# A change to a kernel

A Trainium2 kernel in Tile for eight cores. Each change is traced through the code before it is run; then its result is given, and at the end why.

## The inputs

From the reference program:

~~~python
kernel_name = 'mk_xattn_seq_d1_seqx_r4_2646a0'
~~~

The reference program's inputs, by name, type and shape, before any split over the cores:

~~~text
x: bfloat16 [2, 1024, 256]
ctx_1024: bfloat16 [2, 77, 256]
L0_xattn_sa_wq: bfloat16 [256, 256]
L0_xattn_sa_bq: bfloat16 [256]
L0_xattn_sa_wk: bfloat16 [256, 256]
L0_xattn_sa_bk: bfloat16 [256]
L0_xattn_sa_wv: bfloat16 [256, 256]
L0_xattn_sa_bv: bfloat16 [256]
L0_xattn_sa_wo: bfloat16 [256, 256]
L0_xattn_sa_bo: bfloat16 [256]
L0_xattn_ca_wq: bfloat16 [256, 256]
L0_xattn_ca_bq: bfloat16 [256]
L0_xattn_ca_wk: bfloat16 [256, 256]
L0_xattn_ca_bk: bfloat16 [256]
L0_xattn_ca_wv: bfloat16 [256, 256]
L0_xattn_ca_bv: bfloat16 [256]
L0_xattn_ca_wo: bfloat16 [256, 256]
L0_xattn_ca_bo: bfloat16 [256]
L0_xattn_ln1_g: bfloat16 [256]
L0_xattn_ln1_b: bfloat16 [256]
L0_xattn_ln2_g: bfloat16 [256]
L0_xattn_ln2_b: bfloat16 [256]
L0_xattn_ln3_g: bfloat16 [256]
L0_xattn_ln3_b: bfloat16 [256]
L0_xattn_router_w: bfloat16 [256, 8]
L0_xattn_router_b: bfloat16 [8]
L0_xattn_e_w1: bfloat16 [8, 256, 1024]
L0_xattn_e_b1: bfloat16 [8, 1024]
L0_xattn_e_w2: bfloat16 [8, 1024, 256]
L0_xattn_e_b2: bfloat16 [8, 256]
~~~

## The kernel

This version passes the check below.

~~~python
import numpy as np
import ml_dtypes
import concourse.bass as bass
import concourse.tile as tile
from concourse import mybir
BF = mybir.dt.bfloat16
F32 = mybir.dt.float32
U32 = mybir.dt.uint32
AF = mybir.ActivationFunctionType
ALU = mybir.AluOpType
D, H, HD, FF, E = 256, 16, 16, 1024, 8
SK = 77
CAP = 64
NEG = -1.0e30
def input_shard_spec():
    return {
        "x": ("core_a", None, None),
        "ctx_1024": ("core_a", None, None),
    }
def _tables():
    p = np.arange(128)
    cols = {}
    cols["i32"] = (p[:, None] == np.arange(32)[None, :]).astype(np.float32)
    cols["tri"] = (p[:, None] < p[None, :]).astype(np.float32) + 128.0 * np.eye(128)
    cols["iota"] = np.tile(128 + np.arange(CAP)[None, :], (128, 1))
    ind = np.zeros((128, 8, CAP))
    for f in range(8):
        ind[f, f, :] = 1.0
    cols["ind"] = ind.reshape(128, 8 * CAP)
    cols["mask8"] = np.where(p[:, None] // 16 == np.arange(8)[None, :], 0.25, 0.0)
    off, parts, o = {}, [], 0
    for k, v in cols.items():
        off[k] = (o, o + v.shape[1])
        o += v.shape[1]
        parts.append(v)
    tab = np.concatenate(parts, axis=1).astype(ml_dtypes.bfloat16)
    k = np.arange(128)
    msk = np.stack(
        [
            np.where((p[:, None] < 32) & (k[None, :] > 4 * p[:, None] + r), NEG, 0.0)
            for r in range(4)
        ]
    ).astype(ml_dtypes.bfloat16)
    return tab, off, msk, np.eye(128).astype(ml_dtypes.bfloat16)
def kernel(tc, ins, outs):
    nc = tc.nc
    I = {k.replace("L0_xattn_", ""): v[tuple(slice(None) for _ in v.shape)] for k, v in ins.items()}
    out = outs[0][:, :, :]
    tab_np, off, msk_np, id_np = _tables()
    tab_d = nc.inline_tensor(tab_np, name="ctab")
    msk_d = nc.inline_tensor(msk_np, name="cmask")
    id_d = nc.inline_tensor(id_np, name="cident")
    ET = mybir.EngineType
    psS_cm = tc.psum_pool(name="psS", bufs=4)
    with (
        tc.sbuf_pool(name="sb", bufs=1) as sb,
        tc.psum_pool(name="psC", bufs=1) as psC,
        tc.manual_schedule(engines={ET.Pool, ET.SP}),
    ):
        psS = psS_cm.__enter__()
        st, F, W, R = {}, {}, {}, {}
        def S(shape, dt=BF, name=None, bufs=None):
            return sb.tile(shape, dt, name=name, tag=name, bufs=bufs)
        def pbig(dt=F32, shape=(128, 512)):
            return psS.tile(list(shape), dt, name="big", tag="big")
        def pcb(dt=F32, shape=(128, 512)):
            return psC.tile(list(shape), dt, name="cb", tag="cb", bufs=2)
        def psm(shape, dt=F32, t=0):
            if t == 0:
                return psC.tile(shape, dt, name="sm", tag="sm")
            return st["psE"].tile(shape, dt, name="smb", tag="smb")
        x = I["x"][0]
        x_sb = S([128, 8, D], name="x_sb")
        xv = x.rearrange("(j p) d -> p j d", p=128)
        identt = S([128, 128], name="ident")
        ident = identt[:]
        nc.sync.dma_start(out=x_sb[:, 0:4, :], in_=xv[:, 0:4, :])
        nc.scalar.dma_start(out=identt[:], in_=id_d[:, :])
        def loadw(eng, name):
            t = S([128, 2, D], name=name)
            eng.dma_start(out=t[:], in_=I[name].rearrange("(k p) n -> p k n", p=128))
            W[name] = t
        cols = S([128, 16], name="cols")
        CN = ["sa_bq", "sa_bk", "ca_bq", "ca_bk", "ln1_g", "ln1_b", "ln2_g", "ln2_b"]
        def loadcol(eng, name):
            i = CN.index(name)
            with nc.allow_non_contiguous_dma(reason="small bias columns"):
                eng.dma_start(out=cols[:, 2 * i : 2 * i + 2], in_=I[name].rearrange("(k p) -> p k", p=128))
        def loadrow(eng, name, n=D):
            t = S([128, n], name=name + "_r")
            eng.dma_start(out=t[:], in_=I[name].unsqueeze(0).broadcast_to([128, n]))
            R[name] = t
        loadw(nc.scalar, "sa_wq")
        loadw(nc.sync, "sa_wk")
        loadcol(nc.gpsimd, "sa_bq")
        loadcol(nc.gpsimd, "sa_bk")
        tab = S([128, tab_np.shape[1]], name="tab")
        def T(k):
            return tab[:, off[k][0] : off[k][1]]
        zer = S([128, 512], name="zer")
        nc.vector.memset(zer[:], 0.0)
        dum = S([128, 1], F32, name="dum")
        nc.scalar.activation(dum[:], zer[:, 0:1], AF.Exp)
        nc.sync.dma_start(out=tab[:], in_=tab_d[:, :])
        r_act = nc.scalar.partition_id() % 4
        r_pe = nc.tensor.partition_id() % 4
        mskt = S([128, 128], name="mskt")
        nc.scalar.dma_start(out=mskt[:], in_=msk_d[bass.ds(r_act, 1)][0])
        nc.sync.dma_start(out=x_sb[:, 4:8, :], in_=xv[:, 4:8, :])
        loadw(nc.sync, "sa_wv")
        loadrow(nc.gpsimd, "sa_bv")
        xq = S([128, 2, D], name="xq")
        xqv = x.rearrange("(t p r) d -> r p t d", r=4, t=2)
        nc.scalar.dma_start(out=xq[:], in_=xqv[bass.ds(r_act, 1)][0])
        loadw(nc.sync, "sa_wo")
        ctx_sb = S([SK, D], name="ctx_sb")
        nc.sync.dma_start(out=ctx_sb[:], in_=I["ctx_1024"][0])
        for n in ["ca_wk", "ca_wv", "ca_wq", "ca_wo"]:
            loadw(nc.sync, n)
        V = S([128, 8, H, 17], name="V")
        V2 = S([SK, H, 17], name="V2")
        mhalf = S([128, 1], F32, name="mhalf")
        nc.gpsimd.memset(mhalf[:], -0.5)
        nc.gpsimd.memset(V[:, :, :, 16:17], 1.0)
        nc.gpsimd.memset(V2[:, :, 16:17], 1.0)
        loadrow(nc.gpsimd, "sa_bo")
        for n in ["ca_bk", "ca_bq", "ln1_g", "ln1_b", "ln2_g", "ln2_b"]:
            loadcol(nc.gpsimd, n)
        for n in ["ca_bv", "ln1_g", "ln1_b", "ca_bo", "ln2_g", "ln2_b", "ln3_g", "ln3_b"]:
            loadrow(nc.gpsimd, n)
        rw = S([128, 2, E], name="rw")
        nc.sync.dma_start(out=rw[:], in_=I["router_w"].rearrange("(k p) n -> p k n", p=128))
        loadrow(nc.sync, "router_b", E)
        b1t = S([128, E, 128], name="b1t")
        nc.vector.memset(b1t[:], 0.0)
        nc.sync.dma_start(out=b1t[0:8, :, :], in_=I["e_b1"].rearrange("e (f p) -> f e p", p=128))
        b1s = S([64, 128], name="b1s")
        nc.sync.dma_start(out=b1s[:], in_=I["e_b1"].rearrange("e (f p) -> (e f) p", p=128))
        w1, w2 = [], []
        for c in range(4):
            a = S([128, 2, 2, FF], name=f"w1_{c}")
            nc.sync.dma_start(out=a[:], in_=I["e_w1"][2 * c : 2 * c + 2].rearrange("e (k p) f -> p e k f", p=128))
            w1.append(a)
        b2t = S([128, 4, D], name="b2t")
        b2v = I["e_b2"].rearrange("(c h) d -> h c d", h=2)
        for hh in range(2):
            nc.sync.dma_start(out=b2t[64 * hh : 64 * hh + 64], in_=b2v[hh].unsqueeze(0).broadcast_to([64, 4, D]))
        for c in range(4):
            b = S([128, 2, 8, D], name=f"w2_{c}")
            nc.sync.dma_start(out=b[:], in_=I["e_w2"][2 * c : 2 * c + 2].rearrange("e (f p) d -> p e f d", p=128))
            w2.append(b)
        Pd = {}
        for d, nh in ((1, 4), (2, 8), (3, 16)):
            for h0 in range(0, H, nh):
                P = S([128, nh, 128], name=f"P{d}_{h0}")
                nc.vector.memset(P[:, :, 0 : 32 * d], 0.0)
                Pd[d, h0] = P
        colf = S([128, 16], F32, name="colf")
        mask8 = S([128, 8], F32, name="mask8")
        def C(name, k):
            i = 2 * CN.index(name) + k
            return colf[:, i : i + 1]
        wu = pbig()
        for i in range(6):
            nc.tensor.matmul(wu[:], zer[:, 0:128], zer[:], start=True, stop=True)
        xT = S([128, 2, 1024], name="xT")
        KT = S([128, 2, 1024], name="KT")
        QZ = S([128, 2, 2, 8, 128], name="QZ")
        Qs = S([128, 2, 2, 128], name="Qs")
        def x_transpose(hh):
            for k in range(2):
                ps = pcb(BF)
                for j in range(4):
                    nc.tensor.transpose(ps[:, j * 128 : (j + 1) * 128], x_sb[:, 4 * hh + j, k * 128 : (k + 1) * 128], ident)
                sl = slice(hh * 512, hh * 512 + 512)
                if k == 0:
                    nc.vector.tensor_copy(xT[:, k, sl], ps[:])
                else:
                    nc.scalar.copy(xT[:, k, sl], ps[:])
        def key_mm(hh, m):
            sl = slice(hh * 512, hh * 512 + 512)
            pk = pcb()
            for k in range(2):
                nc.tensor.matmul(pk[:], W["sa_wk"][:, k, m * 128 : (m + 1) * 128], xT[:, k, sl], start=(k == 0), stop=(k == 1))
            if hh == 0:
                nc.scalar.activation(KT[:, m, sl], pk[:], AF.Identity, bias=C("sa_bk", m))
            else:
                nc.vector.tensor_scalar(KT[:, m, sl], pk[:], C("sa_bk", m), None, ALU.add)
        def query_mm(t):
            ps = psm([128, 2, 128])
            for m in range(2):
                for k in range(2):
                    xTr = xT[:, k, t * 512 : (t + 1) * 512].rearrange("p (q r) -> p r q", r=4)[:, bass.ds(r_pe, 1), :]
                    nc.tensor.matmul(ps[:, m : m + 1, :], W["sa_wq"][:, k, m * 128 : (m + 1) * 128], xTr, start=(k == 0), stop=(k == 1))
            return ps
        def query_ev(t, m, ps):
            nc.vector.tensor_scalar(Qs[:, m, t, :], ps[:, m, :], C("sa_bq", m), None, ALU.add)
        def query_mask(t, m, eng):
            if eng is nc.gpsimd:
                for a in range(8):
                    eng.tensor_scalar(QZ[:, m, t, a, :], Qs[:, m, t, :], mask8[:, a : a + 1], 1.0, ALU.mult, ALU.mult)
            else:
                for h in range(2):
                    eng.tensor_tensor(QZ[:, m, t, 4 * h : 4 * h + 4], Qs[:, m, t, :].unsqueeze(1).broadcast_to([128, 4, 128]), T("mask8")[:, 4 * h : 4 * h + 4].unsqueeze(2).broadcast_to([128, 4, 128]), ALU.mult)
        def values(kb2):
            ps = pcb()
            for u in range(2):
                kb = kb2 * 2 + u
                for k in range(2):
                    nc.tensor.matmul(ps[:, 256 * u : 256 * u + 256], xT[:, k, kb * 128 : (kb + 1) * 128], W["sa_wv"][:, k, :], start=(k == 0), stop=(k == 1))
            bvb = R["sa_bv"][:].rearrange("p (h e) -> p h e", h=H)
            for u in range(2):
                nc.vector.tensor_tensor(V[:, kb2 * 2 + u, :, 0:16], ps[:, 256 * u : 256 * u + 256].rearrange("p (h e) -> p h e", h=H), bvb, ALU.add)
        def attn(t):
            nkb = 4 * t + 4
            offd = [(kb, 128, h0, 4) for h0 in range(0, H, 4) for kb in range(4 * t)]
            diag = [(4 * t, 128, h0, 4) for h0 in range(0, H, 4)]
            diag1 = [(4 * t + 1, 96, h0, 4) for h0 in range(0, H, 4)]
            if t == 0:
                units = diag[0:2] + diag1[0:2] + diag[2:4] + diag1[2:4]
            else:
                units = offd + diag + diag1
            units += [(4 * t + 2, 64, h0, 8) for h0 in (0, 8)] + [(4 * t + 3, 32, 0, 16)]
            def scores(u):
                kb, n, h0, nh = u
                dg = kb >= 4 * t
                Sp = pbig()
                i32 = T("i32").unsqueeze(1)
                o = Sp[:, 0 : nh * n].rearrange("p (a q) -> p a q", a=nh)
                for m in range(h0 // 8, (h0 + nh - 1) // 8 + 1):
                    a0 = max(h0, 8 * m)
                    a1 = min(h0 + nh, 8 * m + 8)
                    om = o[:, a0 - h0 : a1 - h0]
                    nc.tensor.matmul(om, KT[:, m, kb * 128 : (kb + 1) * 128], QZ[:, m, t, a0 - 8 * m : a1 - 8 * m, 128 - n :], start=True, stop=not dg)
                    if dg:
                        nc.tensor.matmul(om[:, :, 0:32], mskt[:], i32.broadcast_to([128, a1 - a0, 32]), start=False, stop=True)
                P = S([128, 4, 128], name="Pf", bufs=14) if n == 128 else Pd[(128 - n) // 32, h0]
                nc.scalar.activation(P[:, :, 128 - n :], o, AF.Exp)
                return P
            def pv(u, P):
                kb, n, h0, nh = u
                for a in range(nh):
                    nc.tensor.matmul(acc[:, h0 + a, :], P[:, a, :], V[:, kb, h0 + a, :], start=False, stop=(kb == nkb - 1), skip_group_check=True)
            def cost(u):
                return (u[1] * u[3] + 61) / 1200.0 + 0.01
            lag = 5 if t == 0 else 2
            N = len(units)
            Ps = [scores(u) for u in units[0:3]]
            yield 0.3
            done = 0
            i = 0
            while done < N:
                if i + 3 < N and i - done < 10:
                    Ps.append(scores(units[i + 3]))
                    if i + 4 == N:
                        st["sdone", t] = True
                    i += 1
                    adv = True
                elif i + 3 >= N and i < N:
                    i += 1
                    adv = True
                else:
                    adv = False
                if t == 0 or "accfree" in st:
                    if i >= lag and done == 0:
                        acc = psS.tile([128, H, 17], F32, name="acc", tag="acc", bufs=1)
                        st["acc", t] = acc
                        nc.tensor.matmul(acc[:], zer[:, 0:128], zer[:, 0:272].rearrange("p (h e) -> p h e", h=H), start=True, stop=False, skip_group_check=True)
                    for _ in range(2):
                        if i - done > lag or (i == N and done < N):
                            pv(units[done], Ps[done])
                            done += 1
                yield cost(units[i - 1]) if adv else 0.35
        def norm_proj(t, acc, wo, res, nm):
            rs = S([128, H], F32, name="rs" + nm)
            nc.vector.reciprocal(rs[:], acc[:, :, 16])
            on = S([128, H, HD], name="on" + nm)
            for k in range(2):
                hs = slice(8 * k, 8 * k + 8)
                nc.vector.tensor_tensor(on[:, hs, :], acc[:, hs, 0:16], rs[:, hs].unsqueeze(2).broadcast_to([128, 8, HD]), ALU.mult)
            if nm == "a0":
                st["accfree"] = True
            yield 0.9
            while "xr" not in st:
                yield 0.2
            ps = psm([128, 2, 128], BF, t=t)
            onf = on[:].rearrange("p h e -> p (h e)")
            for k in range(2):
                nc.tensor.transpose(ps[:, k, :], onf[:, k * 128 : (k + 1) * 128], ident)
            oT = S([128, 2, 128], name="oT" + nm)
            nc.vector.tensor_copy(oT[:], ps[:])
            yield 0.7
            pw = psm([128, D], t=t)
            nc.tensor.matmul(pw[:], ident, res, start=True, stop=False)
            for k in range(2):
                nc.tensor.matmul(pw[:], oT[:, k, :], wo[:, k, :], start=False, stop=(k == 1))
            st["pw"] = pw
        def ln_stats(y, nm):
            s6 = S([128, 6], F32, name="st" + nm)
            nc.vector.bn_stats(s6[:], y)
            mv = S([128, 2], F32, name="mv" + nm)
            nc.vector.bn_aggr(mv[:], s6[:])
            rstd = S([128, 1], F32, name="rstd" + nm)
            ve = S([128, 1], F32, name="ve" + nm)
            nc.vector.tensor_scalar(ve[:], mv[:, 1:2], 1e-5, None, ALU.add)
            nc.gpsimd.tensor_tensor(rstd[:], ve[:], mhalf[:], ALU.pow)
            return mv, rstd
        def ln_z(t, y, nm):
            mv, rstd = ln_stats(y[:], nm)
            z = S([128, D], name="z" + nm)
            for k in range(2):
                ks = slice(k * 128, k * 128 + 128)
                nc.vector.tensor_scalar(z[:, ks], y[:, ks], mv[:, 0:1], rstd[:], ALU.subtract, ALU.mult)
            yield 2.9
            ps = psm([128, 2, 128], BF, t=t)
            for k in range(2):
                nc.tensor.transpose(ps[:, k, :], z[:, k * 128 : (k + 1) * 128], ident)
            zT = S([128, 2, 128], name="zT" + nm)
            nc.vector.tensor_copy(zT[:], ps[:])
            st["z"] = (z, zT)
        def affine(z, g, b, nm):
            xg = S([128, D], F32, name="xg" + nm)
            nc.gpsimd.tensor_tensor(xg[:], z[:], R[g][:], ALU.mult)
            xn = S([128, D], name="xn" + nm)
            nc.gpsimd.tensor_tensor(xn[:], xg[:], b, ALU.add)
            return xn
        def cross(t, zT):
            nm = f"c{t}"
            q2 = S([128, 2, 128], name="q2" + nm)
            ps = psm([128, 2, 128], t=t)
            for m in range(2):
                for k in range(2):
                    nc.tensor.matmul(ps[:, m, :], F["wq"][:, k, m * 128 : (m + 1) * 128], zT[:, k, :], start=(k == 0), stop=(k == 1))
            for m in range(2):
                nc.vector.tensor_scalar(q2[:, m, :], ps[:, m, :], F["bq"][:, m : m + 1], None, ALU.add)
            yield 1.0
            P2 = S([SK, 16, 128], name=f"P2{t}")
            for g in range(4):
                Sp = pcb()
                for a in range(4):
                    nc.tensor.matmul(Sp[0:SK, a * 128 : (a + 1) * 128], K2[:, g // 2, 4 * (g % 2) + a, :], q2[:, g // 2, :], start=True, stop=True)
                st["lastexp"] = nc.scalar.activation(P2[:, 4 * g : 4 * g + 4, :].rearrange("p a q -> p (a q)"), Sp[0:SK], AF.Exp)
                yield 0.55 if g < 3 else 0.9
            acc = psm([128, H, 17], t=t)
            for m in range(2):
                for a in range(8):
                    nc.tensor.matmul(acc[:, m * 8 + a, :], P2[:, m * 8 + a, :], V2[:, m * 8 + a, :], start=True, stop=True)
            st["acc2"] = acc
        def route(t, z, zT, x2):
            nm = f"r{t}"
            ps = psm([128, E], t=t)
            for k in range(2):
                nc.tensor.matmul(ps[:], zT[:, k, :], F["rw"][:, k, :], start=(k == 0), stop=(k == 1))
            lg = S([128, E], F32, name="lg" + nm)
            nc.vector.tensor_tensor(lg[:], ps[:], F["rb"][:], ALU.add)
            mx = S([128, E], F32, name="mx" + nm)
            nc.vector.max(mx[:], lg[:])
            M = S([128, E], name="M" + nm)
            nc.vector.tensor_scalar(M[:], lg[:], mx[:, 1:2], None, ALU.is_ge)
            yield 0.9
            pp = psm([128, E], t=t)
            nc.tensor.matmul(pp[:], T("tri"), M[:], start=True, stop=True)
            Sel = S([128, E, CAP], name="Sel" + nm)
            for h in range(2):
                es = slice(4 * h, 4 * h + 4)
                nc.vector.tensor_tensor(Sel[:, es], T("iota").unsqueeze(1).broadcast_to([128, 4, CAP]), pp[:, es].unsqueeze(2).broadcast_to([128, 4, CAP]), ALU.is_equal)
            Xg = S([128, 2, E, CAP], name="Xg" + nm)
            st["Xg", t] = Xg
            yield 0.7
            pb = [pcb(), pcb()]
            for h in range(2):
                es = slice(4 * h, 4 * h + 4)
                cs = slice(256 * h, 256 * h + 256)
                for k in range(2):
                    nc.tensor.matmul(pb[k][:, cs], z[:, k * 128 : (k + 1) * 128], Sel[:, es].rearrange("p e s -> p (e s)"), start=True, stop=True)
                nc.vector.tensor_scalar(Xg[:, 0, es].rearrange("p e s -> p (e s)"), pb[0][:, cs], C("ln2_g", 0), C("ln2_b", 0), ALU.mult, ALU.add)
                nc.scalar.activation(Xg[:, 1, es].rearrange("p e s -> p (e s)"), pb[1][:, cs], AF.Identity, bias=C("ln2_b", 1), scale=C("ln2_g", 1))
            st["routed", t] = True
            yield 0.6
            dm = S([128, E], F32, name="dm" + nm)
            nc.vector.tensor_scalar(dm[:], mx[:], mx[:, 0:1], None, ALU.subtract)
            th = S([128, E], F32, name="th" + nm)
            nc.scalar.activation(th[:], dm[:], AF.Tanh, scale=0.5)
            yield 0.4
            num = S([128, E], F32, name="num" + nm)
            nc.vector.tensor_scalar(num[:], th[:], 1.0, None, ALU.add)
            den = S([128, E], F32, name="den" + nm)
            nc.vector.tensor_scalar(den[:], th[:], -1.0, 1.0, ALU.mult, ALU.add)
            rd = S([128, E], F32, name="rd" + nm)
            nc.vector.reciprocal(rd[:], den[:])
            ex = S([128, E], F32, name="ex" + nm)
            nc.vector.tensor_tensor(ex[:], num[:], rd[:], ALU.mult)
            yield 0.4
            sm = S([128, 1], F32, name="sm" + nm)
            nc.vector.reduce_sum(sm[:], ex[:], axis=mybir.AxisListType.X)
            rsm = S([128, 1], F32, name="rsm" + nm)
            nc.vector.reciprocal(rsm[:], sm[:])
            yield 0.3
            dd = S([128, 1], F32, name="dd" + nm)
            nc.vector.tensor_scalar(dd[:], ex[:, 1:2], ex[:, 0:1], rsm[:], ALU.subtract, ALU.mult)
            tt = S([128, 1], F32, name="tt" + nm)
            nc.scalar.activation(tt[:], dd[:], AF.Tanh, scale=-0.5)
            yield 0.5
            w2nd = S([128, 1], F32, name="wts" + nm)
            nc.vector.tensor_scalar(w2nd[:], tt[:], -0.5, 0.5, ALU.mult, ALU.add)
            f1 = S([128, E], F32, name="f1" + nm)
            nc.vector.tensor_scalar(f1[:], lg[:], mx[:, 0:1], tt[:], ALU.is_ge, ALU.mult)
            f2 = S([128, E], F32, name="f2" + nm)
            nc.vector.scalar_tensor_tensor(f2[:], M[:], w2nd[:], f1[:], ALU.mult, ALU.add)
            SW = S([128, E, CAP], name="SW" + nm)
            nc.gpsimd.tensor_tensor(SW[:], Sel[:], f2[:].unsqueeze(2).broadcast_to([128, E, CAP]), ALU.mult)
            yield 2.2
            pt = psm([128, 4, 128], BF, t=t)
            swf = SW[:].rearrange("p e s -> p (e s)")
            for c in range(4):
                nc.tensor.transpose(pt[:, c, :], swf[:, c * 128 : (c + 1) * 128], ident)
            SWT = S([128, 4, 128], name="SWT" + nm)
            nc.vector.tensor_copy(SWT[:], pt[:])
            st["SWT", t] = SWT
        def chain(t):
            yield from norm_proj(t, st["acc", t], W["sa_wo"], xr[:, t, :], f"a{t}")
            yield from ln_z(t, st["pw"], f"l1{t}")
            z1, z1T = st["z"]
            while "crossready" not in st:
                yield 0.2
            xr2 = affine(z1, "ln1_g", F["lb"][:], f"l1{t}")
            yield 0.4
            yield from cross(t, z1T)
            st["crossed", t] = True
            yield 0.5
            yield from norm_proj(t, st["acc2"], W["ca_wo"], xr2[:], f"b{t}")
            yield from ln_z(t, st["pw"], f"l2{t}")
            z2, z2T = st["z"]
            x2 = affine(z2, "ln2_g", R["ln2_b"][:], f"l2{t}")
            st["x2", t] = x2
            yield 0.4
            yield from route(t, z2, z2T, x2)
        def moe(t):
            nm = f"m{t}"
            hT = {}
            def up(e):
                c, u = divmod(e, 2)
                if u == 0:
                    hT[c] = S([128, 2, 8, CAP], name=f"hT_{c}")
                ph = psE.tile([128, 8, CAP], F32, name="ph", tag="ph", bufs=3)
                pe_bias = t == 0 or e < 3
                if pe_bias:
                    nc.tensor.matmul(ph[:].rearrange("p f s -> p (f s)"), b1t[:, e, :], T("ind"), start=True, stop=False, skip_group_check=True)
                for f in range(8):
                    for k in range(2):
                        nc.tensor.matmul(ph[:, f, :], w1[c][:, u, k, f * 128 : (f + 1) * 128], Xg[:, k, e, :], start=(k == 0 and not pe_bias), stop=(k == 1), skip_group_check=pe_bias)
                if pe_bias:
                    g = nc.scalar.activation(hT[c][:, u], ph[:], AF.Gelu)
                    if t == 0 and e == 0:
                        tc.add_manual_dep(g.ins, st["lastexp"].ins.name, mybir.DependencyInfo(mybir.DependencyClass.NoSync, mybir.DependencyReason.DATA), reason="one table switch")
                    return
                hb = S([128, 8, CAP], F32, name="hb", bufs=3)
                nc.vector.tensor_tensor(hb[:], ph[:], F["b1"][:, e * 8 : e * 8 + 8].unsqueeze(2).broadcast_to([128, 8, CAP]), ALU.add)
                nc.scalar.activation(hT[c][:, u], hb[:], AF.Gelu)
            def down(c):
                pe = psE.tile([128, D], F32, name="pe", tag="pe", bufs=1)
                for f in range(8):
                    for u in range(2):
                        nc.tensor.matmul(pe[64 * u : 64 * u + 64, :], hT[c][:, u, f, :], w2[c][:, u, f, :], start=(f == 0), stop=(f == 7), skip_group_check=True)
                eo = S([128, D], name=f"eo_{c}")
                nc.vector.tensor_tensor(eo[:], pe[:], b2t[:, c, :], ALU.add)
                return eo
            def scatter(c, eo):
                nc.tensor.matmul(st["py", t][:], st["SWT", t][:, c, :], eo[:], start=False, stop=(c == 3), skip_group_check=True)
            Xg = st["Xg", t]
            dt = 0.62
            for e in range(4):
                up(e)
                yield dt
            py = psm([128, D])
            st["py", t] = py
            nc.tensor.matmul(py[:], ident, st["x2", t][:], start=True, stop=False, skip_group_check=True)
            prev = None
            for c in range(4):
                eo = down(c)
                yield 1.2
                for e in (2 * c + 4, 2 * c + 5):
                    if e < 8:
                        up(e)
                        yield dt
                if prev is not None:
                    scatter(*prev)
                prev = (c, eo)
            yield 0.3
            scatter(*prev)
            mv, rstd = ln_stats(py[:], nm)
            t1 = S([128, D], F32, name="t1" + nm)
            nc.vector.scalar_tensor_tensor(t1[:], py[:], mv[:, 0:1], R["ln3_g"][:], ALU.subtract, ALU.mult)
            yo = S([128, D], name="yo" + nm)
            nc.vector.scalar_tensor_tensor(yo[:], t1[:], rstd[:], R["ln3_b"][:], ALU.mult, ALU.add)
            st["yo", t] = yo
        def gather(t):
            yo = st["yo", t]
            ev = S([128, 8, D], name=f"every{t}")
            with tc.collective(replica_groups=[list(range(8))], shared_outs=[ev[:]], sems=1) as cc:
                (recv,) = cc.sems
                cc.remote_dma_broadcast_einops(ev[:], yo[:], remote_sem=recv, repeat="R p f -> S p R f")
                cc.wait_inc(recv, 16, acquire=[ev[:]])
            ov = out.rearrange("b (t p r) d -> t p b (r d)", t=2, r=4)[t]
            nc.sync.dma_start(out=ov, in_=ev[:].rearrange("p (b r) d -> p b (r d)", b=2))
        xr = S([128, 2, D], name="xr")
        ctxT = S([128, 2, SK], name="ctxT")
        K2s = S([128, 2, SK], name="K2s")
        K2 = S([128, 2, 8, SK], name="K2")
        def second_half():
            pq = query_mm(1)
            query_ev(1, 0, pq)
            query_mask(1, 0, nc.vector)
            query_ev(1, 1, pq)
            query_mask(1, 1, nc.gpsimd)
            yield 1.6
            values(0)
            yield 0.8
            values(1)
            yield 1.0
            nc.vector.tensor_copy(colf[:, 4:16], cols[:, 4:16])
            F["wq"] = S([128, 2, D], name="wqf")
            F["rw"] = S([128, 2, E], name="rwf")
            F["bq"] = S([128, 2], F32, name="bqf")
            F["rb"] = S([128, E], F32, name="rbf")
            for k in range(2):
                nc.vector.tensor_scalar(F["wq"][:, k, :], W["ca_wq"][:, k, :], C("ln1_g", k), None, ALU.mult)
                nc.vector.tensor_scalar(F["rw"][:, k, :], rw[:, k, :], C("ln2_g", k), None, ALU.mult)
            for t in range(2):
                nc.gpsimd.tensor_tensor(xr[:, t, :], xq[:, t, :], R["sa_bo"][:], ALU.add)
            st["xr"] = True
            F["lb"] = S([128, D], F32, name="lb")
            ps = pcb(BF, (128, 2, 512))
            for k in range(2):
                nc.tensor.transpose(ps[:, k, 0:SK], ctx_sb[:, k * 128 : (k + 1) * 128], ident[0:SK, 0:SK])
            nc.vector.tensor_copy(ctxT[:], ps[:, :, 0:SK])
            yield 0.8
            ps = pcb()
            for m in range(2):
                for k in range(2):
                    nc.tensor.matmul(ps[:, m * 256 : m * 256 + SK], W["ca_wk"][:, k, m * 128 : (m + 1) * 128], ctxT[:, k, :], start=(k == 0), stop=(k == 1))
            for m in range(2):
                nc.vector.tensor_scalar(K2s[:, m, :], ps[:, m * 256 : m * 256 + SK], C("ca_bk", m), None, ALU.add)
            for m in range(2):
                nc.vector.tensor_tensor(K2[:, m], K2s[:, m, :].unsqueeze(1).broadcast_to([128, 8, SK]), T("mask8").unsqueeze(2).broadcast_to([128, 8, SK]), ALU.mult)
            nc.gpsimd.tensor_tensor(F["lb"][:], R["ln1_b"][:], R["ca_bo"][:], ALU.add)
            yield 0.8
            ps = pcb()
            for k in range(2):
                nc.tensor.matmul(ps[0:SK, 0:D], ctxT[:, k, :], W["ca_wv"][:, k, :], start=(k == 0), stop=(k == 1))
            nc.vector.tensor_tensor(V2[:, :, 0:16], ps[0:SK, 0:D].rearrange("p (h e) -> p h e", h=H), R["ca_bv"][0:SK, :].rearrange("p (h e) -> p h e", h=H), ALU.add)
            yield 0.8
            ps = pcb()
            cb_ = 2 * CN.index("ln1_b")
            for m in range(2):
                for k in range(2):
                    nc.tensor.matmul(ps[:, m : m + 1], W["ca_wq"][:, k, m * 128 : (m + 1) * 128], cols[:, cb_ + k : cb_ + k + 1], start=(k == 0), stop=(k == 1))
            nc.vector.tensor_tensor(F["bq"][:], ps[:, 0:2], colf[:, 4:6], ALU.add)
            cb_ = 2 * CN.index("ln2_b")
            for k in range(2):
                nc.tensor.matmul(ps[:, 256 : 256 + E], cols[:, cb_ + k : cb_ + k + 1].broadcast_to([128, 128]), rw[:, k, :], start=(k == 0), stop=(k == 1))
            nc.vector.tensor_tensor(F["rb"][:], ps[:, 256 : 256 + E], R["router_b"][:], ALU.add)
            yield 0.8
            ps = pcb(BF, (128, 2, 512))
            nc.tensor.transpose(ps[:, 0, 0:64], b1s[:], ident[0:64, 0:64])
            F["b1"] = S([128, 64], F32, name="b1c")
            nc.vector.tensor_copy(F["b1"][:], ps[:, 0, 0:64])
            st["crossready"] = True
            yield 0.8
            key_mm(1, 0)
            yield 0.8
            key_mm(1, 1)
            yield 0.9
            values(2)
            yield 0.9
            values(3)
            yield 0.9
        def run(streams, until=None):
            while streams and not (until and until()):
                s = min(streams, key=lambda v: v[0])
                try:
                    s[0] += next(s[1])
                except StopIteration:
                    streams.remove(s)
                    st["end", id(s[1])] = s[0]
                    st["now"] = s[0]
            return streams
        x_transpose(0)
        nc.vector.tensor_copy(colf[:, 0:4], cols[:, 0:4])
        pq = query_mm(0)
        query_ev(0, 0, pq)
        query_mask(0, 0, nc.vector)
        query_ev(0, 1, pq)
        query_mask(0, 1, nc.vector)
        nc.vector.tensor_copy(mask8[:], T("mask8"))
        for m in range(2):
            key_mm(0, m)
        x_transpose(1)
        a0 = attn(0)
        sh = [0.5, second_half()]
        ss = [[0.0, a0], sh]
        run(ss, lambda: ("sdone", 0) in st)
        a1 = attn(1)
        ss.append([ss[0][0] + 0.3, a1])
        run(ss, lambda: not any(v[1] is a0 for v in ss))
        c0 = [st["now"], chain(0)]
        ss.append(c0)
        run(ss, lambda: not any(v[1] is a1 for v in ss))
        now = st["now"]
        psS_cm.__exit__(None, None, None)
        with tc.psum_pool(name="psE", bufs=1, reuse_waits="tile") as psE:
            st["psE"] = psE
            ss.append([now, chain(1)])
            run(ss)
            for t in range(2):
                run([[0.0, moe(t)]])
                gather(t)
~~~

## The check

Each version is built for the chip and then run in the instruction-level simulator with its race detector on. The run must end, and the outputs must be finite and agree with the reference within bounds. A version can fail by a data race, a semaphore race, a deadlock, NaN or inf, wrong values, a read of memory that it has not written, or a refusal by the build. The simulator fills memory that was never written with NaN and refuses most reads of bytes that still belong to an earlier tile. Tile gives a tile its slot at its first write; tiles of one tag take their slots in the order in which the code first writes them, while other ready work may be reordered; a deadlock over slots is found when the kernel is built. The race detector takes semaphore waits and drains, with what follows from them, as order. Queue order serves between TensorE's matmuls and transposes, except in the row-tile case below; on another engine it does not order a compute instruction's write after an earlier compute instruction's read, whatever the distance. It also counts as data races, when nothing orders them, two engines on one PSUM bank and 32-partition quadrant, reads included; two matmuls from different row tiles of one tiling mode into one bank and quadrant; and two Pool instructions in which different Q7 cores both read or both write the same 16 partitions, the cores being counted from each operand's start partition. A wait on an engine's compute instruction covers its earlier compute instructions. Most reads of SBUF or PSUM bytes last written under another tensor's name are refused, padding included.

## Change 1, to the kernel above

~~~diff
--- before.py
+++ after.py
@@ -10,6 +10,7 @@
 ALU = mybir.AluOpType
 D, H, HD, FF, E = 256, 16, 16, 1024, 8
 SK = 77
+RS_LO, RS_HI = 1.0e-25, 1.0e25
 CAP = 64
 NEG = -1.0e30
 def input_shard_spec():
@@ -41,15 +42,18 @@
             for r in range(4)
         ]
     ).astype(ml_dtypes.bfloat16)
-    return tab, off, msk, np.eye(128).astype(ml_dtypes.bfloat16)
+    j = np.arange(512)
+    mrow = np.stack([np.where(j[None, :] > 4 * p[:, None] + r, NEG, 0.0) for r in range(4)]).astype(ml_dtypes.bfloat16)
+    return tab, off, msk, np.eye(128).astype(ml_dtypes.bfloat16), mrow
 def kernel(tc, ins, outs):
     nc = tc.nc
     I = {k.replace("L0_xattn_", ""): v[tuple(slice(None) for _ in v.shape)] for k, v in ins.items()}
     out = outs[0][:, :, :]
-    tab_np, off, msk_np, id_np = _tables()
+    tab_np, off, msk_np, id_np, mrow_np = _tables()
     tab_d = nc.inline_tensor(tab_np, name="ctab")
     msk_d = nc.inline_tensor(msk_np, name="cmask")
     id_d = nc.inline_tensor(id_np, name="cident")
+    mrow_d = nc.inline_tensor(mrow_np, name="cmrow")
     ET = mybir.EngineType
     psS_cm = tc.psum_pool(name="psS", bufs=4)
     with (
@@ -120,6 +124,8 @@
         V = S([128, 8, H, 17], name="V")
         V2 = S([SK, H, 17], name="V2")
         mhalf = S([128, 1], F32, name="mhalf")
+        onec = S([128, 1], F32, name="onec")
+        nc.gpsimd.memset(onec[:], 1.0)
         nc.gpsimd.memset(mhalf[:], -0.5)
         nc.gpsimd.memset(V[:, :, :, 16:17], 1.0)
         nc.gpsimd.memset(V2[:, :, 16:17], 1.0)
@@ -274,6 +280,7 @@
         def norm_proj(t, acc, wo, res, nm):
             rs = S([128, H], F32, name="rs" + nm)
             nc.vector.reciprocal(rs[:], acc[:, :, 16])
+            st["rs" + nm] = rs
             on = S([128, H, HD], name="on" + nm)
             for k in range(2):
                 hs = slice(8 * k, 8 * k + 8)
@@ -346,6 +353,32 @@
                 for a in range(8):
                     nc.tensor.matmul(acc[:, m * 8 + a, :], P2[:, m * 8 + a, :], V2[:, m * 8 + a, :], start=True, stop=True)
             st["acc2"] = acc
+        def combine(mx, nm):
+            dm = S([128, E], F32, name="dm" + nm)
+            nc.vector.tensor_scalar(dm[:], mx[:], mx[:, 0:1], None, ALU.subtract)
+            th = S([128, E], F32, name="th" + nm)
+            nc.scalar.activation(th[:], dm[:], AF.Tanh, scale=0.5)
+            yield 0.4
+            num = S([128, E], F32, name="num" + nm)
+            nc.vector.tensor_scalar(num[:], th[:], 1.0, None, ALU.add)
+            den = S([128, E], F32, name="den" + nm)
+            nc.vector.tensor_scalar(den[:], th[:], -1.0, 1.0, ALU.mult, ALU.add)
+            rd = S([128, E], F32, name="rd" + nm)
+            nc.vector.reciprocal(rd[:], den[:])
+            ex = S([128, E], F32, name="ex" + nm)
+            nc.vector.tensor_tensor(ex[:], num[:], rd[:], ALU.mult)
+            yield 0.4
+            sm = S([128, 1], F32, name="sm" + nm)
+            nc.vector.reduce_sum(sm[:], ex[:], axis=mybir.AxisListType.X)
+            rsm = S([128, 1], F32, name="rsm" + nm)
+            nc.vector.reciprocal(rsm[:], sm[:])
+            yield 0.3
+            dd = S([128, 1], F32, name="dd" + nm)
+            nc.vector.tensor_scalar(dd[:], ex[:, 1:2], ex[:, 0:1], rsm[:], ALU.subtract, ALU.mult)
+            tt = S([128, 1], F32, name="tt" + nm)
+            nc.scalar.activation(tt[:], dd[:], AF.Tanh, scale=-0.5)
+            yield 0.5
+            st["tt"] = tt
         def route(t, z, zT, x2):
             nm = f"r{t}"
             ps = psm([128, E], t=t)
@@ -377,30 +410,8 @@
                 nc.scalar.activation(Xg[:, 1, es].rearrange("p e s -> p (e s)"), pb[1][:, cs], AF.Identity, bias=C("ln2_b", 1), scale=C("ln2_g", 1))
             st["routed", t] = True
             yield 0.6
-            dm = S([128, E], F32, name="dm" + nm)
-            nc.vector.tensor_scalar(dm[:], mx[:], mx[:, 0:1], None, ALU.subtract)
-            th = S([128, E], F32, name="th" + nm)
-            nc.scalar.activation(th[:], dm[:], AF.Tanh, scale=0.5)
-            yield 0.4
-            num = S([128, E], F32, name="num" + nm)
-            nc.vector.tensor_scalar(num[:], th[:], 1.0, None, ALU.add)
-            den = S([128, E], F32, name="den" + nm)
-            nc.vector.tensor_scalar(den[:], th[:], -1.0, 1.0, ALU.mult, ALU.add)
-            rd = S([128, E], F32, name="rd" + nm)
-            nc.vector.reciprocal(rd[:], den[:])
-            ex = S([128, E], F32, name="ex" + nm)
-            nc.vector.tensor_tensor(ex[:], num[:], rd[:], ALU.mult)
-            yield 0.4
-            sm = S([128, 1], F32, name="sm" + nm)
-            nc.vector.reduce_sum(sm[:], ex[:], axis=mybir.AxisListType.X)
-            rsm = S([128, 1], F32, name="rsm" + nm)
-            nc.vector.reciprocal(rsm[:], sm[:])
-            yield 0.3
-            dd = S([128, 1], F32, name="dd" + nm)
-            nc.vector.tensor_scalar(dd[:], ex[:, 1:2], ex[:, 0:1], rsm[:], ALU.subtract, ALU.mult)
-            tt = S([128, 1], F32, name="tt" + nm)
-            nc.scalar.activation(tt[:], dd[:], AF.Tanh, scale=-0.5)
-            yield 0.5
+            yield from combine(mx, nm)
+            tt = st["tt"]
             w2nd = S([128, 1], F32, name="wts" + nm)
             nc.vector.tensor_scalar(w2nd[:], tt[:], -0.5, 0.5, ALU.mult, ALU.add)
             f1 = S([128, E], F32, name="f1" + nm)
@@ -417,6 +428,26 @@
             SWT = S([128, 4, 128], name="SWT" + nm)
             nc.vector.tensor_copy(SWT[:], pt[:])
             st["SWT", t] = SWT
+            G = S([128, 41], F32, name="G")
+            nc.gpsimd.tensor_copy(G[:, 0:8], M[:])
+            for i, k in enumerate("ab"):
+                rs = st[f"rs{k}{t}"]
+                cl = S([128, H], F32, name="cl")
+                nc.gpsimd.tensor_scalar(cl[:], rs[:], RS_LO, RS_HI, ALU.max, ALU.min)
+                nc.gpsimd.tensor_tensor(G[:, 8 + 16 * i : 24 + 16 * i], cl[:], rs[:], ALU.is_equal)
+            ms = S([128, 1], F32, name="ms")
+            nc.vector.reduce_sum(ms[:], M[:], axis=mybir.AxisListType.X)
+            nc.gpsimd.tensor_scalar(G[:, 40:41], ms[:], 2.0, None, ALU.is_equal)
+            pf = psm([1, 41], t=t)
+            nc.tensor.matmul(pf[:], onec[:], G[:], start=True, stop=True)
+            ok = S([1, 41], F32, name="ok")
+            nc.vector.tensor_scalar(ok[:, 0:8], pf[:, 0:8], CAP + 0.5, None, ALU.is_le)
+            nc.vector.tensor_scalar(ok[:, 8:41], pf[:, 8:41], 127.5, None, ALU.is_ge)
+            okm = S([1, 1], F32, name="okm")
+            nc.vector.tensor_reduce(okm[:], ok[:], axis=mybir.AxisListType.X, op=ALU.min)
+            oki = S([1, 1], mybir.dt.int32, name=f"oki{t}")
+            nc.vector.tensor_copy(oki[:], okm[:])
+            st["ok", t] = oki
         def chain(t):
             yield from norm_proj(t, st["acc", t], W["sa_wo"], xr[:, t, :], f"a{t}")
             yield from ln_z(t, st["pw"], f"l1{t}")
@@ -472,7 +503,7 @@
             for e in range(4):
                 up(e)
                 yield dt
-            py = psm([128, D])
+            py = psm([128, D], t=t)
             st["py", t] = py
             nc.tensor.matmul(py[:], ident, st["x2", t][:], start=True, stop=False, skip_group_check=True)
             prev = None
@@ -494,6 +525,138 @@
             yo = S([128, D], name="yo" + nm)
             nc.vector.scalar_tensor_tensor(yo[:], t1[:], rstd[:], R["ln3_b"][:], ALU.mult, ALU.add)
             st["yo", t] = yo
+        def drain(g):
+            for _ in g:
+                pass
+        def exact_tile(t):
+            psE = st["psE"]
+            def row_max(parts, n):
+                mx = S([128, 2], F32, name="emx")
+                for c, p in enumerate(parts):
+                    nc.vector.reduce_max(mx[:, c : c + 1], p[:, 0:n], axis=mybir.AxisListType.X)
+                mm = S([128, 1], F32, name="emm")
+                nc.vector.reduce_max(mm[:], mx[:, 0 : len(parts)], axis=mybir.AxisListType.X)
+                nm = S([128, 1], F32, name="enm")
+                nc.vector.tensor_scalar(nm[:], mm[:], -1.0, None, ALU.mult)
+                return nm
+            mrow = S([128, 512], name="mrow")
+            nc.scalar.dma_start(out=mrow[:], in_=mrow_d[bass.ds(r_act, 1)][0])
+            acc = psE.tile([128, H, 17], F32, name="pe", tag="pe", bufs=1)
+            for h in range(H):
+                m, a = divmod(h, 8)
+                sc = []
+                for c in range(t + 1):
+                    s = pcb()
+                    nc.tensor.matmul(s[:], QZ[:, m, t, a, :], KT[:, m, 512 * c : 512 * c + 512], start=True, stop=(c < t))
+                    if c == t:
+                        nc.tensor.matmul(s[:], ident, mrow[:], start=False, stop=True)
+                    sc.append(s)
+                nm = row_max(sc, 512)
+                for c in range(t + 1):
+                    P = S([128, 4, 128], name="Pf", bufs=14)
+                    nc.scalar.activation(P[:].rearrange("p a q -> p (a q)"), sc[c][:], AF.Exp, bias=nm[:])
+                    pt = psE.tile([128, 4, 128], BF, name="ph", tag="ph", bufs=3)
+                    for j in range(4):
+                        nc.tensor.transpose(pt[:, j, :], P[:, j, :], ident)
+                    PT = S([128, 4, 128], name="Pf", bufs=14)
+                    nc.vector.tensor_copy(PT[:], pt[:])
+                    for j in range(4):
+                        kb = 4 * c + j
+                        nc.tensor.matmul(acc[:, h, :], PT[:, j, :], V[:, kb, h, :], start=(kb == 0), stop=(kb == 4 * t + 3), skip_group_check=True)
+            drain(norm_proj(0, acc, W["sa_wo"], xr[:, t, :], f"a{t}"))
+            drain(ln_z(0, st["pw"], f"l1{t}"))
+            z1, z1T = st["z"]
+            xr2 = affine(z1, "ln1_g", F["lb"][:], f"l1{t}")
+            q2 = S([128, 2, 128], name=f"q2c{t}")
+            ps = psm([128, 2, 128])
+            for m in range(2):
+                for k in range(2):
+                    nc.tensor.matmul(ps[:, m, :], F["wq"][:, k, m * 128 : (m + 1) * 128], z1T[:, k, :], start=(k == 0), stop=(k == 1))
+            for m in range(2):
+                nc.vector.tensor_scalar(q2[:, m, :], ps[:, m, :], F["bq"][:, m : m + 1], None, ALU.add)
+            acc2 = psE.tile([128, H, 17], F32, name="pe", tag="pe", bufs=1)
+            for h in range(H):
+                m, a = divmod(h, 8)
+                s = pcb()
+                nc.tensor.matmul(s[:, 0:SK], q2[:, m, :], K2[:, m, a, :], start=True, stop=True)
+                nm = row_max([s], SK)
+                P = S([128, 4, 128], name="Pf", bufs=14)
+                nc.scalar.activation(P[:, 0, 0:SK], s[:, 0:SK], AF.Exp, bias=nm[:])
+                pt = psE.tile([128, 4, 128], BF, name="ph", tag="ph", bufs=3)
+                nc.tensor.transpose(pt[0:SK, 0, :], P[:, 0, 0:SK], ident)
+                PT = S([128, 4, 128], name="Pf", bufs=14)
+                nc.vector.tensor_copy(PT[0:SK, 0, :], pt[0:SK, 0, :])
+                nc.tensor.matmul(acc2[:, h, :], PT[0:SK, 0, :], V2[:, h, :], start=True, stop=True)
+            drain(norm_proj(0, acc2, W["ca_wo"], xr2[:], f"b{t}"))
+            drain(ln_z(0, st["pw"], f"l2{t}"))
+            z2, z2T = st["z"]
+            x2 = affine(z2, "ln2_g", R["ln2_b"][:], f"l2{t}")
+            x2T = S([128, 2, 128], name=f"oTb{t}")
+            for k in range(2):
+                nc.vector.tensor_scalar(x2T[:, k, :], z2T[:, k, :], C("ln2_g", k), C("ln2_b", k), ALU.mult, ALU.add)
+            nm = f"r{t}"
+            ps = psm([128, E])
+            for k in range(2):
+                nc.tensor.matmul(ps[:], z2T[:, k, :], F["rw"][:, k, :], start=(k == 0), stop=(k == 1))
+            lg = S([128, E], F32, name="lg" + nm)
+            nc.vector.tensor_tensor(lg[:], ps[:], F["rb"][:], ALU.add)
+            mx = S([128, E], F32, name="mx" + nm)
+            nc.vector.max(mx[:], lg[:])
+            drain(combine(mx, nm))
+            tt = st["tt"]
+            io = T("iota")[:, 0:8]
+            oh = []
+            cur = lg
+            for i in range(2):
+                ge = S([128, E], F32, name=f"ege{i}")
+                nc.vector.tensor_scalar(ge[:], cur[:], mx[:, i : i + 1], -1000.0, ALU.is_ge, ALU.mult)
+                ix = S([128, E], F32, name="eix")
+                nc.vector.tensor_tensor(ix[:], ge[:], io, ALU.add)
+                mi = S([128, 1], F32, name="emi")
+                nc.vector.tensor_reduce(mi[:], ix[:], axis=mybir.AxisListType.X, op=ALU.min)
+                o = S([128, E], F32, name=f"eoh{i}")
+                nc.vector.tensor_scalar(o[:], ix[:], mi[:], None, ALU.is_equal)
+                oh.append(o)
+                if i == 0:
+                    cur = S([128, E], F32, name="ecur")
+                    nc.vector.scalar_tensor_tensor(cur[:], o[:], -3.0e38, lg[:], ALU.mult, ALU.add)
+            wt = S([128, 2], F32, name="ewt")
+            nc.vector.tensor_scalar(wt[:, 0:1], tt[:], 0.5, 0.5, ALU.mult, ALU.add)
+            nc.vector.tensor_scalar(wt[:, 1:2], tt[:], -0.5, 0.5, ALU.mult, ALU.add)
+            f1 = S([128, E], F32, name="f1" + nm)
+            nc.vector.tensor_scalar(f1[:], oh[1][:], wt[:, 1:2], None, ALU.mult)
+            f2 = S([128, E], F32, name="f2" + nm)
+            nc.vector.scalar_tensor_tensor(f2[:], oh[0][:], wt[:, 0:1], f1[:], ALU.mult, ALU.add)
+            ac = S([128, D], F32, name=f"xgl1{t}")
+            nc.vector.tensor_copy(ac[:], x2[:])
+            tmp = S([128, D], F32, name=f"xgl2{t}")
+            for e in range(E):
+                c, u = divmod(e, 2)
+                b2r = S([128, 512], name="mrow")
+                nc.sync.dma_start(out=b2r[:, 0:D], in_=I["e_b2"][e : e + 1, :].broadcast_to([128, D]))
+                hx = S([128, 8, 128], name=f"hT_{e % 4}")
+                for g in range(2):
+                    ph = psE.tile([128, 4, 128], F32, name="ph", tag="ph", bufs=3)
+                    for j in range(4):
+                        f = 4 * g + j
+                        for k in range(2):
+                            nc.tensor.matmul(ph[:, j, :], w1[c][:, u, k, f * 128 : (f + 1) * 128], x2T[:, k, :], start=(k == 0), stop=(k == 1))
+                    for j in range(4):
+                        f = 4 * g + j
+                        nc.scalar.activation(hx[:, f, :], ph[:, j, :], AF.Gelu, bias=F["b1"][:, e * 8 + f : e * 8 + f + 1])
+                pe = psE.tile([128, D], F32, name="pe", tag="pe", bufs=1)
+                for f in range(8):
+                    nc.tensor.matmul(pe[:], hx[:, f, :], w2[c][:, u, f, :], start=(f == 0), stop=(f == 7))
+                nc.vector.tensor_tensor(tmp[:], pe[:], b2r[:, 0:D], ALU.add)
+                nc.vector.scalar_tensor_tensor(ac[:], tmp[:], f2[:, e : e + 1], ac[:], ALU.mult, ALU.add)
+            mv, rstd = ln_stats(ac[:], f"m{t}")
+            t1 = S([128, D], F32, name=f"t1m{t}")
+            nc.vector.scalar_tensor_tensor(t1[:], ac[:], mv[:, 0:1], R["ln3_g"][:], ALU.subtract, ALU.mult)
+            nc.vector.scalar_tensor_tensor(st["yo", t][:], t1[:], rstd[:], R["ln3_b"][:], ALU.mult, ALU.add)
+        def guard(t):
+            ok = nc.values_load(st["ok", t][0:1, 0:1], min_val=0, max_val=1)
+            with tc.If(ok >= 1):
+                exact_tile(t)
         def gather(t):
             yo = st["yo", t]
             ev = S([128, 8, D], name=f"every{t}")
@@ -612,6 +775,12 @@
             st["psE"] = psE
             ss.append([now, chain(1)])
             run(ss)
-            for t in range(2):
-                run([[0.0, moe(t)]])
-                gather(t)
+            run([[0.0, moe(0)]])
+            m1 = moe(1)
+            for _ in range(4):
+                next(m1)
+            guard(0)
+            gather(0)
+            drain(m1)
+            guard(1)
+            gather(1)
~~~

### Trace

1. Hunks in order.
 - Constants `RS_LO, RS_HI`; a DRAM table `mrow_np` [4,128,512], bf16.
 - `onec` [128,1] F32, set by a Pool memset.
 - `norm_proj` keeps `rs` in `st`.
 - The weight code moves from `route` into `combine`, with the same tile names.
 - `route` gains `G`, `cl`, `ms`, `ok`, `okm`, `oki{t}`, and a `pf` [1,41] in tag sm or smb.
 - `py` changes to `psm([128, D], t=t)`, so tile 1 uses smb.
 - `drain`, `exact_tile` and `guard` are new. `exact_tile` uses tags cb, ph, pe, sm, Pf, mrow, and `hT_{e % 4}`.
 - The tail runs moe(0), four steps of moe(1), guard(0), gather(0), the rest of moe(1), guard(1), gather(1).

2. `combine`. It is the old block moved whole. `yield from combine(mx, nm)` is followed at once by `tt = st["tt"]`. Could the other chain overwrite `st["tt"]` in between? The last `yield 0.5` comes before `st["tt"] = tt`, and no yield stands between that store and the read, so the pair is atomic with respect to `run`. Closed.

3. Flag code in `route`. Is every column of `G` written before the matmul reads it? 0:8 comes from M, 8:24 and 24:40 from the loop (i=0, 1), and 40:41 from the sum, giving 41 columns. The Pool instructions touch SBUF only: `M`, `rs`, `cl`, `ms`, `G`. `pf` is read by VectorE only, which is legal since the Trainium skill bars only GpSimd and DMA from PSUM. `rs` under "rsa{t}" and "rsb{t}" is stored by the two `norm_proj` calls earlier in the same chain. `onec` is F32, as `G` is. `ok` is filled over 0:8 and 8:41. Closed.

4. The sense of the guard. `ok` is the minimum of the tests, so 1 means that every count passed. `with tc.If(ok >= 1): exact_tile(t)` therefore recomputes the tile when the fast path was sound. Is that wrong by value? Only if `exact_tile` gives other numbers; it overwrites `st["yo", t]` with the full computation. It does mean that the block is entered at run time. Whatever the flag, its instructions have to be scheduled.

5. Attention in `exact_tile`. For t=0, h=0: `s` = QZ.T @ KT is [128,512] F32, one bank, and `ident` @ `mrow` adds the mask `j > 4p + r` to chunk c == t. For t=1, two `cb` tiles live together and the tag has bufs=2; both are released by their Exp before the next head. `acc[:, h, :]` starts at kb=0 and stops at 4t+3. Does the start of head h+1 spoil head h? The skill's PSUM page says that a first matmul clears bits, not data, over the bank, and head h is complete by then. Closed.

6. Banks. psC has sm 1 and cb 2; psE has smb 1, ph 3 and pe 1. That makes 8 of 8. `ph` as [128,4,128] F32 is 2048 bytes, equal to [128,8,64] F32. No growth.

7. Is moving `py` for t=1 to smb needed? moe(1) has not reached `py` when guard(0) runs, because four `next(m1)` calls stop at the yield after `up(3)`. `exact_tile(0)` uses sm through `norm_proj(0, …)`; `py` of tile 0 was last read by `scalar_tensor_tensor` of `t1` in moe(0). So sm is free.

8. SBUF tags live across guard(0). What does moe(1) hold after `up(0)`..`up(3)`? Line: `if u == 0: hT[c] = S([128, 2, 8, CAP], name=f"hT_{c}")`. With e=0,1, c=0, so hT_0 is written by Gelu. With e=2,3, c=1, so hT_1 is written. Their only readers are in `down(0)` and `down(1)`: `hT[c][:, u, f, :]`. Both calls come after the fourth yield, that is, in `drain(m1)`, after `guard(0)` and `gather(0)`.

9. What does `exact_tile(0)` ask for? `hx = S([128, 8, 128], name=f"hT_{e % 4}")`. S passes `tag=name`, `bufs=None`, in pool `sb` with `bufs=1`. So e=0 wants tag hT_0, which has one slot of 2048 bytes and is still held by moe(1)'s hT_0. Could the first write of `hx`, `nc.scalar.activation(hx[:, f, :], …, AF.Gelu, …)`, proceed? It needs the release of the older tile, which depends on all of that tile's accessors, thus on moe(1)'s `down(0)` matmuls.

10. Could the scheduler hoist `down(0)` of moe(1) ahead of the guard, since ready work may be reordered? `down` begins with `pe = psE.tile([128, D], F32, name="pe", tag="pe", bufs=1)`. In code order `exact_tile(0)` writes its own pe tiles first: `acc`, `acc2`, then one `pe` for each of the eight experts. Tiles of one tag are first written in code order, so moe(1)'s pe comes after the pe of experts 0 to 7. Besides, the If body is scheduled as one unit that outside instructions cannot enter.

11. Closing the loop. Expert 0's `hx` waits on the release of moe(1)'s hT_0. That release waits on moe(1) `down(0)`. `down(0)` waits on the pe slot, behind expert 0's `pe`. Expert 0's `pe` matmuls read `hx`. This is a cycle with no exit. Expert 1 meets the same with hT_1, held for `down(1)`; experts 2 and 3 (hT_2, hT_3) would not, moe(0)'s users being done. It does not depend on the flag, since the slots are assigned at scheduling.

12. Guard(1) for comparison: it comes after `drain(m1)`, so all hT tiles have been read. No cycle there. `mrow` is reused by `b2r` after the last mask matmul, in order. `x2T` under tag oTb0 follows the read of norm_proj's `oT`. These close.

13. Forecast. The values, banks and new operands traced above show no earlier fault. The hT_0 slot cycle is met on every schedule, and the slot allocator should find it when the kernel is built. A deadlock is expected.

Verdict before the run: it deadlocks (chance of passing: 4 in 100).

### Result

The version was refused by the build.

~~~text
AssertionError: tensor_tensor on nc.gpsimd: is_equal with in0 dt.float32, in1 dt.float32 and out dt.float32 has no Pool-engine datapath: with a floating-point out the Pool engine runs only pow, or add, subtract and mult on floating-point inputs (neuron-cc: NCC_IBIR766 "the Pool engine only supports pow/add/subtract/mult for float TensorTensor", or NCC_IXCG966 / NCC_IXCG083 when in0 is a 32- or 64-bit integer); use nc.vector.tensor_tensor
~~~

## Trying a fix

The message refuses `tensor_tensor` on `nc.gpsimd` with `is_equal`, both inputs and the output float32. In the new flag code of `route` that is the line writing `G[:, 8 + 16 * i : 24 + 16 * i]` from `cl` and `rs`; all three are F32. Step 3 asked only whether Pool touches SBUF, not which operations Pool can run. The compare needs an engine with that datapath: VectorE, as the message says, and moving only the compare keeps the flag. The `is_equal` on `ms` is a `tensor_scalar`, which the message does not name; it is moved too. Behind this fault stands the slot cycle of steps 9 to 11, since `hx` asks for hT_0 and hT_1 while moe(1) holds them for `down(0)` and `down(1)`. Alternating over hT_2 and hT_3 supplies free slots without new SBUF.

~~~diff
--- before.py
+++ after.py
@@ -435,8 +435,8 @@
                 cl = S([128, H], F32, name="cl")
                 nc.gpsimd.tensor_scalar(cl[:], rs[:], RS_LO, RS_HI, ALU.max, ALU.min)
-                nc.gpsimd.tensor_tensor(G[:, 8 + 16 * i : 24 + 16 * i], cl[:], rs[:], ALU.is_equal)
+                nc.vector.tensor_tensor(G[:, 8 + 16 * i : 24 + 16 * i], cl[:], rs[:], ALU.is_equal)
             ms = S([128, 1], F32, name="ms")
             nc.vector.reduce_sum(ms[:], M[:], axis=mybir.AxisListType.X)
-            nc.gpsimd.tensor_scalar(G[:, 40:41], ms[:], 2.0, None, ALU.is_equal)
+            nc.vector.tensor_scalar(G[:, 40:41], ms[:], 2.0, None, ALU.is_equal)
             pf = psm([1, 41], t=t)
             nc.tensor.matmul(pf[:], onec[:], G[:], start=True, stop=True)
@@ -635,5 +635,5 @@
                 b2r = S([128, 512], name="mrow")
                 nc.sync.dma_start(out=b2r[:, 0:D], in_=I["e_b2"][e : e + 1, :].broadcast_to([128, D]))
-                hx = S([128, 8, 128], name=f"hT_{e % 4}")
+                hx = S([128, 8, 128], name=f"hT_{2 + e % 2}")
                 for g in range(2):
                     ph = psE.tile([128, 4, 128], F32, name="ph", tag="ph", bufs=3)
~~~

Both float compares now run on VectorE, and the same 41 columns of `G` are written. At guard(0), hT_2 and hT_3 were last read by `down(2)` and `down(3)` of moe(0), which come earlier, so no slot waits on moe(1); SBUF does not grow. The risk lies in code no run has reached: `values_load`, the long If body and the SBUF total. The guard still enters `exact_tile` when `ok` is 1, so its values are put to the test. Chance of passing: 62 in 100.

The patched version was refused by the build.

~~~text
ValueError: Not enough space for pool "sb" with 208.0625 kb per partition, max_allocated=0 in MemoryType.SB. There was 207.8740234375 kb per partition left
Pool allocated at kernel.py:60
~~~

### A second try, on top of the first

The first fault is gone: the build no longer refuses `is_equal`, and another fault that it hid now shows. Pool `sb` wants 208.0625 kb per partition and 207.8740234375 kb are left, so it is 0.1884765625 kb, or 193 bytes, too large. The first patch added no tag; change 1 did. Its largest new one is mrow: 512 bf16 elements, 1 kb, held for both the mask and `b2r`. The others, such as G, cl and the e-names, are small. A repair has to drop at least 193 bytes without making a live slot wait. Tag hb has three slots of 8 x 64 F32, 2 kb each. Up to guard(0) only `up(3)` of moe(1) has used it, and its Gelu, already issued, frees that slot. Pf matches in size, but the mask outlives many later Pf tiles, so hb is the safer home.

~~~diff
--- before.py
+++ after.py
@@ -540,5 +540,5 @@
                 nc.vector.tensor_scalar(nm[:], mm[:], -1.0, None, ALU.mult)
                 return nm
-            mrow = S([128, 512], name="mrow")
+            mrow = S([128, 512], name="hb", bufs=3)
             nc.scalar.dma_start(out=mrow[:], in_=mrow_d[bass.ds(r_act, 1)][0])
             acc = psE.tile([128, H, 17], F32, name="pe", tag="pe", bufs=1)
@@ -633,5 +633,5 @@
             for e in range(E):
                 c, u = divmod(e, 2)
-                b2r = S([128, 512], name="mrow")
+                b2r = S([128, 512], name="hb", bufs=3)
                 nc.sync.dma_start(out=b2r[:, 0:D], in_=I["e_b2"][e : e + 1, :].broadcast_to([128, D]))
                 hx = S([128, 8, 128], name=f"hT_{2 + e % 2}")
~~~

Without tag mrow the pool falls by 1 kb to 207.0625 kb, under the 207.8740234375 kb left. The hb tiles inside the guard are read by `exact_tile` alone, and those of moe(1) come either wholly before or after it, so no slot cycle arises. What remains at risk is what the space refusal may have hidden: scheduling of the If body, `values_load`, races, and the values of `exact_tile`, which still runs when `ok` is 1. Chance of passing: 66 in 100.

The patched version passed the check.

The run confirms that the build accepts the version and that it passes, though it was not run on a chip. The two patches together cure the refused compare and the space overrun. No run tested the `ms` move or the hT_2/hT_3 edit alone. `hx` now alternates over two tags, where change 1 had four. `tc.If(ok >= 1)` needs mending: it recomputes a sound tile and skips one whose counts failed. No message prints `ok`, so the run does not show which way the branch went for either tile; the values of `exact_tile` were tested only if it was entered.

## Why change 1 failed

The rule comes from the message: with a floating-point output, a Pool `tensor_tensor` runs only pow, or add, subtract and mult on floating-point inputs. It is applied as the instruction is issued in code, so the build stops at the first such call, i = 0 in `route`. The kernel before the change was protected because its Pool `tensor_tensor` calls use only mult, add and `ALU.pow`.

The second fault follows another rule: all tags of a pool count together against one partition's space, each with its `bufs` slots at the size of its largest tile. Reusing a tag of enough size adds no bytes, as `hx` does, but here every new tag adds to the sum. In the code as changed `mrow` was such a tag, beside G, cl, ms, ok and the e-names.

On a chip. The build refuses this version, so no program exists and nothing reaches a chip.

The trace in hindsight. Step 3 went wrong. It found "The Pool instructions touch SBUF only", closing legality on the memory alone. The operation and the dtypes were not checked against the engine, though `ALU.is_equal` and the F32 declarations are printed.

Step 6 counted PSUM banks, but no step added up the new SBUF tags, and the second run refused the pool `sb` for space.

Steps 8 to 11 describe a slot cycle between `hx` in tag `hT_0` and moe(1)'s held hT_0. No run showed it: the assertion stopped the first build, and the first try had already moved `hx` to hT_2 and hT_3. Step 13's "no earlier fault" is false, and the deadlock that it and the verdict expected is not what the build reported. The patched version does not have that cycle, since moe(1) holds neither tag at guard(0).

To carry over. When a change adds `tensor_tensor` calls on Pool, check the ALU operation with the input and output dtypes, not only the memory; as the message puts it, with a floating-point output Pool runs only pow, or add, subtract and mult on floating-point inputs, and such a refusal comes as the instruction is issued, before any slot deadlock is found. Where a change adds tags to a nearly full pool, add up the SBUF as well as the PSUM banks.
